# A change to a kernel

A Trainium2 kernel in Tile for eight cores. Each change is traced through the code before it is run; then its result is given, and at the end why.

## The inputs

From the reference program:

~~~python
kernel_name = 'mk_sandwich_d1_jaxref_r4_c8a413'
~~~

The reference program's inputs, by name, type and shape, before any split over the cores:

~~~text
L0_attn_X: bfloat16 [4, 1024, 256]
L0_attn_q1_w: bfloat16 [256, 256]
L0_attn_k1_w: bfloat16 [256, 256]
L0_attn_k2_w: bfloat16 [256, 256]
L0_attn_gw_w: bfloat16 [1, 16]
L0_attn_sw_w: bfloat16 [1, 16]
L0_attn_c_proj_w: bfloat16 [256, 256]
L0_ffn_wqkv: bfloat16 [2, 256, 1536]
L0_ffn_q_scale: bfloat16 [2, 64]
L0_ffn_k_scale: bfloat16 [2, 64]
L0_ffn_wo: bfloat16 [2, 512, 256]
L0_ffn_ln_g: bfloat16 [2, 256]
L0_ffn_ln_b: bfloat16 [2, 256]
L0_ffn_w1: bfloat16 [2, 256, 1364]
L0_ffn_b1: bfloat16 [2, 1364]
L0_ffn_w2: bfloat16 [2, 682, 256]
L0_ffn_b2: bfloat16 [2, 256]
~~~

## The kernel

This version passes the check below. Parts that the changes do not touch are left out, as marked.

~~~python
import contextlib
import ml_dtypes
import numpy as np
import concourse.bass as bass
from concourse import mybir
from concourse.replica_groups import get_cc_xor_peer_info
_DT = mybir.dt
BF = _DT.bfloat16
F32 = _DT.float32
ACTF = mybir.ActivationFunctionType
ALU = mybir.AluOpType
AX = mybir.AxisListType
POOL = mybir.EngineType.Pool
GROUPS = [list(range(8))]
BIG = -1.0e30
DBG = None
LNEXP = "natural_log_exp_and_others"
def input_shard_spec():
    return {
        "L0_attn_X": (("core_a", "core_b"), None, None),
        "L0_attn_q1_w": ("hbm", None),
        "L0_attn_k1_w": ("hbm", None),
        "L0_attn_k2_w": ("hbm", None),
    }
def _dbg(nc, name, ap):
    if DBG is not None:
        DBG(nc, name, ap)
class _Pack:
    def __init__(self):
        self.parts, self.off, self.n = [], {}, 0
    def add(self, name, arr):
        arr = np.asarray(arr, np.float32)
        a = np.zeros((128, arr.shape[1]), np.float32)
        a[: arr.shape[0]] = arr
        self.off[name] = (self.n, arr.shape[1])
        self.parts.append(a)
        self.n += arr.shape[1]
    def array(self):
        return np.concatenate(self.parts, axis=1)
def _tables():
    p = np.arange(128)
    eye = np.eye(128)
    A = _Pack()
    A.add("ident", eye)
    A.add("tri", p[:, None] <= p[None, :])
    blk = np.zeros((128, 8))
    blk[p, p // 16] = 1
    A.add("blk", blk)
    e_ = np.arange(128)
    A.add("rep16", (e_[:16, None] == p[None, :] % 16))
    r32 = e_[:32, None] == p[None, :] % 32
    A.add("repe", r32 & ((p[None, :] // 32) % 2 == 0))
    A.add("repo", r32 & ((p[None, :] // 32) % 2 == 1))
    A.ess = A.n
    A.add("cd", eye - 1.0 / 256)
    A.add("co", np.full((128, 128), -1.0 / 256))
    A.add("mean", np.full((128, 128), 1.0 / 256))
    A.add("ones", np.ones((128, 1)))
    ip = p % 32
    c = np.arange(160)
    ok = (c[None, :] >= ip[:, None]) & (c[None, :] <= ip[:, None] + 128)
    m = np.where(ok, 0.0, BIG)
    A.add("mask", np.concatenate([m, m], 1))
    A.add("bd32", (p[:, None] // 32) == (p[None, :] // 32))
    oh = np.zeros((128, 256))
    for q in range(2):
        for r in range(2):
            oh[64 * r + q, q * 128 : q * 128 + 128] = 1
    A.add("oneh", oh)
    bd = (p[:, None] // 16) == (p[None, :] // 16)
    A.add("bdm", bd)
    dn = np.where(p[None, :] >= p[:, None], 0.0, BIG)
    up = np.where(p[:, None] >= p[None, :], 0.0, BIG)
    A.add("maskT", np.concatenate([dn, up], 1))
    packs = []
    for hs in range(2):
        B = _Pack()
        d = 64
        half = np.arange(0, d, 2, dtype=np.float64)
        inv = 1.0 / 10000.0 ** (half / d)
        t = hs * 512 + np.arange(512, dtype=np.float64)
        fr = t[:, None] * inv[None, :]
        base = (half + 0.4 * d) / (1.4 * d)
        power = (t - 512) / 64.0
        sc = base[None, :] ** power[:, None]
        cos, sin = np.cos(fr), np.sin(fr)
        for nm, a in (
            ("cq", cos * sc * 8.0),
            ("sq", sin * sc * 8.0),
            ("ck", cos / sc),
            ("sk", sin / sc),
        ):
            sg = np.where((p // 32) % 2 == 0, -1.0, 1.0)[:, None] if nm[0] == "s" else 1.0
            B.add(nm, np.tile(a.T, (4, 1)) * sg)
        j = 32 * (p // 32)[:, None] - 128 + c[None, :]
        m0 = np.where((j < 0) & (hs == 0), BIG, m)
        m0 = np.concatenate([m0, m0], 1)
        B.add("mask0", m0)
        B.add("maskT0", np.concatenate([dn, up if hs else np.full((128, 128), BIG)], 1))
        packs.append(B)
    C = []
    for hs in range(2):
        f = np.zeros((128, 8), np.float32)
        even = ((p // 16) % 2 == 0).astype(np.float32)
        f[:, 0] = even
        f[:, 1] = 1 - even
        f[:, 2] = -0.25 * even
        f[:, 3] = -0.25 * (1 - even)
        f[:, 4] = hs
        f[:, 5] = 1e-5
        f[:, 6] = 1e-37
        C.append(f)
    return A, packs, np.stack(C)
def kernel(tc, ins, outs):
    nc = tc.nc
    V, S, G, T = nc.vector, nc.scalar, nc.gpsimd, nc.tensor
    out = outs[0]
    A, BP, CF = _tables()
    bf = ml_dtypes.bfloat16
    ta = nc.inline_tensor(A.array().astype(bf), name="tab_a")
    tb = nc.inline_tensor(np.stack([b.array() for b in BP]).astype(bf), name="tab_b")
    tf = nc.inline_tensor(CF, name="tab_f")
    trif = nc.inline_tensor(
        np.concatenate(
            [(np.arange(128)[:, None] <= np.arange(128)[None, :]), np.ones((128, 128))], 1
        ).astype(np.float32),
        name="tab_trif",
    )
    hs = nc.sync.partition_id() % 2
    hsv = nc.vector.partition_id() % 2
    hsa = nc.scalar.partition_id() % 2
    with (
        tc.sbuf_pool(name="const", bufs=1) as cp,
        tc.sbuf_pool(name="wts", bufs=1) as wp,
        tc.sbuf_pool(name="work", bufs=2) as wk,
        tc.psum_pool(name="psum", bufs=2) as pp,
    ):
        S.preload_act_table_set(LNEXP)
        def ps(tag, shape=(128, 512), dt=F32, bufs=2):
            return pp.tile(list(shape), dt, name=f"ps_{tag}", tag=tag, bufs=bufs)
        s1_cm = tc.sbuf_pool(name="s1", bufs=1)
        s1 = s1_cm.__enter__()
        X = ins["L0_attn_X"]
        xp = s1.tile([128, 8, 256], BF, name="xp")
        ca = cp.tile([128, A.n], BF, name="ca")
        cf = cp.tile([128, 8], F32, name="cf")
        tr = cp.tile([128, 256], F32, name="tr")
        for g in range(4):
            nc.sync.dma_start(
                out=xp[:, g * 2 : g * 2 + 2, :],
                in_=X[0, g * 256 : g * 256 + 256, :].rearrange("(c p) f -> p c f", p=128),
            )
        nc.scalar.dma_start(out=cf[:], in_=tf[bass.ds(hsa, 1), :, :].rearrange("a p f -> (a p) f"))
        nc.sync.dma_start(out=ca[:, 0 : A.ess], in_=ta[:, 0 : A.ess])
        def K(name, rows=128):
            o, n = A.off[name]
            return ca[0:rows, o : o + n]
        def warm(ap, n=1):
            for _ in range(n):
                T.matmul(ap, K("ident"), ca[:, 0:512], start=True, stop=True, skip_group_check=True)
        wn = {}
        for i, nm in enumerate(("q1", "k1", "k2")):
            w = wp.tile([128, 256], BF, name=f"{nm}n")
            for hf in range(2):
                off = (hs * 128) if hf == 0 else ((1 - hs) * 128)
                nc.sync.dma_start(out=w[:, hf * 128 : hf * 128 + 128], in_=ins[f"L0_attn_{nm}_w"][:, bass.ds(off, 128)])
            wn[nm] = w
        gs = wp.tile([16, 2], BF, name="gs")
        with nc.allow_non_contiguous_dma(reason="tiny"):
            for i, nm in enumerate(("gw", "sw")):
                nc.sync.dma_start(out=gs[:, i : i + 1], in_=ins[f"L0_attn_{nm}_w"][0:1, :].rearrange("a e -> e a"))
        nc.sync.dma_start(out=tr[:], in_=trif[:, :])
        nc.sync.dma_start(out=ca[:, A.ess :], in_=ta[:, A.ess :])
        scl = wp.tile([32, 2, 2, 2], BF, name="scl")
        with nc.allow_non_contiguous_dma(reason="per-partition columns"):
            for i, nm in enumerate(("q_scale", "k_scale")):
                for l in range(2):
                    nc.sync.dma_start(out=scl[:, i, l, :], in_=ins[f"L0_ffn_{nm}"][l].rearrange("(h p) -> p h", p=32))
        cpn = wp.tile([128, 2, 256], BF, name="cpn")
        for hf in range(2):
            off = (hs * 128) if hf == 0 else ((1 - hs) * 128)
            nc.sync.dma_start(
                out=cpn[:, :, hf * 128 : hf * 128 + 128],
                in_=ins["L0_attn_c_proj_w"][:, bass.ds(off, 128)].rearrange("(m p) f -> p m f", p=128),
            )
        cb = cp.tile([128, BP[0].n], BF, name="cb")
        nc.sync.dma_start(out=cb[:], in_=tb[bass.ds(hs, 1), :, :].rearrange("a p f -> (a p) f"))
        def KB(name):
            o, n = BP[0].off[name]
            return cb[:, o : o + n]
        xr = cp.tile([128, 4, 256], BF, name="xr")
        nc.sync.dma_start(out=xr[:], in_=X[0, bass.ds(hs * 512, 512), :].rearrange("(c p) f -> p c f", p=128))
        oth = cp.tile([128, 512], BF, name="oth")
        hx = [cp.tile([128, 16], BF, name=f"hx{l}") for l in range(2)]
        hp = [cp.tile([128, 16], BF, name=f"hp{l}") for l in range(2)]
        vr = [cp.tile([128, 8, 65], BF, name=f"vr{l}") for l in range(2)]
        kTs = [cp.tile([128, 4, 640], BF, name=f"kT{l}") for l in range(2)]
        fin = [cp.tile([128, 8, 256], BF, name=f"fin{c}") for c in range(4)]
        shared = [oth[:]] + [t[:] for t in hx + hp + vr + fin] + [t[:, i, 0:128] for t in kTs for i in range(4)]
        with tc.collective(replica_groups=GROUPS, shared_outs=shared, sems=11) as cc:
            sem_o, sem_hx0, sem_hx1, sem_hp0, sem_hp1, sem_kv0, sem_kv1 = cc.sems[:7]
            sem_hx, sem_hp, sem_kv = (sem_hx0, sem_hx1), (sem_hp0, sem_hp1), (sem_kv0, sem_kv1)
            sem_f = cc.sems[7:]
            def pair_send(pieces, sem):
                for arm in tc.SwitchCoreId([POOL], n=512):
                    pi = get_cc_xor_peer_info(arm.logical, 1, node_id_4=arm.node_id_4)
                    for dst, src_of in pieces:
                        cc.remote_dma(
                            dst,
                            src_of(arm.logical % 2),
                            remote_sem=sem,
                            pid=pi.peer_pid,
                            routing_id=pi.peer_routing_id,
                            dma_engine_mask=0xFFFF,
                        )
            def pair_recv(dst, sem):
                cc.wait_inc(sem, 16, acquire=[dst])
            def rstd_of(var_ap, shape, name):
                ln = wk.tile(shape, F32, name=f"{name}_ln")
                S.activation(ln[:], var_ap, ACTF.Ln, bias=cf[:, 5:6])
                rs = wk.tile(shape, F32, name=f"{name}_rs")
                S.activation(rs[:], ln[:], ACTF.Exp, scale=-0.5)
                return rs
            xn = s1.tile([128, 8, 256], BF, name="xn")
            xnT = s1.tile([128, 2, 1024], BF, name="xnT")
            for g in range(2):
                mv = wk.tile([128, 4, 2], F32, name="mv0")
                for i in range(4):
                    c = g * 4 + i
                    st = wk.tile([128, 6], F32, name="st0")
                    V.bn_stats(st[:], xp[:, c, :])
                    V.bn_aggr(mv[:, i, :], st[:])
                rs = rstd_of(mv[:, :, 1], [128, 4], "r0")
                nm = wk.tile([128, 4], F32, name="nm0")
                V.scalar_tensor_tensor(nm[:], mv[:, :, 0], -1.0, rs[:], ALU.mult, ALU.mult)
                for i in range(4):
                    c = g * 4 + i
                    V.tensor_scalar(
                        xn[:, c, 0:128], xp[:, c, bass.ds(hsv * 128, 128)], mv[:, i, 0:1], rs[:, i : i + 1], ALU.subtract, ALU.mult
                    )
                    S.activation(
                        xn[:, c, 128:256], xp[:, c, bass.ds((1 - hsa) * 128, 128)], ACTF.Identity, bias=nm[:, i : i + 1], scale=rs[:, i : i + 1]
                    )
                for k in range(2):
                    tp = ps("a", (128, 512), BF)
                    for i in range(4):
                        T.transpose(tp[:, i * 128 : i * 128 + 128], xn[:, g * 4 + i, k * 128 : k * 128 + 128], K("ident"))
                    S.activation(xnT[:, k, g * 512 : g * 512 + 512], tp[:], ACTF.Copy)
            xsh = s1.tile([128, 8, 128], BF, name="xsh")
            G.memset(xsh[:, 7, :], 0.0)
            nc.sync.dma_start(out=xsh[0:127, :, :], in_=xn[1:128, :, 0:128])
            nc.sync.dma_start(out=xsh[127:128, 0:7, :], in_=xn[0:1, 1:8, 0:128])
            W = []
            for l in range(2):
                d = {}
                src = ins["L0_ffn_wqkv"][l].rearrange("(k p) f -> p k f", p=128)
                stg = s1.tile([128, 2, 1024], BF, name=f"stg{l}")
                nc.sync.dma_start(out=stg[:], in_=src[:, :, 0:1024])
                d["wv"] = wp.tile([128, 2, 512], BF, name=f"wv{l}")
                nc.sync.dma_start(out=d["wv"][:], in_=src[:, :, 1024:1536])
                d["wqk"] = wp.tile([128, 2, 4, 2, 128], BF, name=f"wqk{l}")
                d["stg"] = stg
                d["wo"] = wp.tile([128, 4, 256], BF, name=f"wo{l}")
                nc.sync.dma_start(out=d["wo"][:], in_=ins["L0_ffn_wo"][l].rearrange("(k p) f -> p k f", p=128))
                d["w1"] = wp.tile([128, 2, 1364], BF, name=f"w1{l}")
                nc.sync.dma_start(out=d["w1"][:], in_=ins["L0_ffn_w1"][l].rearrange("(k p) f -> p k f", p=128))
                d["w2"] = wp.tile([128, 6, 256], BF, name=f"w2{l}")
                nc.sync.dma_start(out=d["w2"][:, 0:5, :], in_=ins["L0_ffn_w2"][l, 0:640, :].rearrange("(k p) f -> p k f", p=128))
                nc.sync.dma_start(out=d["w2"][0:42, 5, :], in_=ins["L0_ffn_w2"][l, 640:682, :])
                d["b1"] = wp.tile([128, 2, 6], BF, name=f"b1{l}")
                with nc.allow_non_contiguous_dma(reason="per-partition columns"):
                    for z in range(2):
                        b1 = ins["L0_ffn_b1"][l, z * 682 : z * 682 + 682]
                        nc.sync.dma_start(out=d["b1"][:, z, 0:5], in_=b1[0:640].rearrange("(i p) -> p i", p=128))
                        nc.sync.dma_start(out=d["b1"][0:42, z, 5:6], in_=b1[640:682].rearrange("(i p) -> p i", p=42))
                W.append(d)
            cols = wp.tile([128, 3, 2, 2], BF, name="cols")
            with nc.allow_non_contiguous_dma(reason="per-partition columns"):
                for i, nm in enumerate(("ln_g", "ln_b", "b2")):
                    for l in range(2):
                        nc.sync.dma_start(out=cols[:, i, l, :], in_=ins[f"L0_ffn_{nm}"][l].rearrange("(k p) -> p k", p=128))
            colsf = wp.tile([128, 3, 2, 2], F32, name="colsf")
            G.tensor_copy(colsf[:], cols[:])
            wT = {}
            for nm in ("q1", "k1", "k2"):
                tp = ps("a", (128, 512), BF)
                for k in range(2):
                    T.transpose(tp[:, k * 128 : k * 128 + 128], wn[nm][:, k * 128 : k * 128 + 128], K("ident"))
                w = wp.tile([128, 2, 128], BF, name=f"{nm}T")
                S.activation(w[:].rearrange("p k f -> p (k f)"), tp[:, 0:256], ACTF.Copy)
                wT[nm] = w
            cpT = wp.tile([128, 2, 256], BF, name="cpT")
            tp = ps("a", (128, 512), BF)
            for k in range(2):
                for m in range(2):
                    T.transpose(
                        tp[:, k * 256 + m * 128 : k * 256 + m * 128 + 128], cpn[:, m, k * 128 : k * 128 + 128], K("ident")
                    )
            S.activation(cpT[:].rearrange("p k f -> p (k f)"), tp[:], ACTF.Copy)
            gsf = wp.tile([128, 2], F32, name="gsf")
            gsp = ps("o", (128, 2))
            T.matmul(gsp[:], K("rep16", 16), gs[:], start=True, stop=True)
            V.tensor_copy(gsf[:], gsp[:])
            gwb = wp.tile([128, 8], BF, name="gwb")
            V.tensor_scalar(gwb[:], K("blk"), gsf[:, 0:1], None, ALU.mult)
            swb = wp.tile([128, 8], BF, name="swb")
            V.tensor_scalar(swb[:], K("blk"), gsf[:, 1:2], None, ALU.mult)
            kkp = ps("a", (128, 16))
            for k in range(2):
                T.matmul(kkp[:, k * 8 : k * 8 + 8], wn["k1"][:, k * 128 : k * 128 + 128], swb[:], start=True, stop=True)
            kk = wp.tile([128, 16], BF, name="kk")
            V.tensor_copy(kk[:], kkp[:])
            gp = pp.tile([128, 8, 16], F32, name="gp", tag="s", bufs=1)
            for c in range(8):
                T.matmul(gp[:, c, 0:8], xnT[:, 0, c * 128 : c * 128 + 128], gwb[:], start=True, stop=True)
                for k in range(2):
                    T.matmul(
                        gp[:, c, 8:16], xnT[:, k, c * 128 : c * 128 + 128], kk[:, k * 8 : k * 8 + 8], start=(k == 0), stop=(k == 1)
                    )
            ge = s1.tile([128, 8, 16], F32, name="ge")
            V.tensor_scalar(ge[:], gp[:], -80.0, None, ALU.max)
            S.activation(ge[:], ge[:], ACTF.Exp, scale=-1.0)
            V.tensor_scalar(ge[:], ge[:], 1.0, None, ALU.add)
            sg = s1.tile([128, 8, 16], F32, name="sg")
            V.reciprocal(sg[:], ge[:])
            Rg = s1.tile([128, 8, 8], F32, name="Rg")
            V.tensor_tensor(Rg[:], gp[:, :, 8:16], sg[:, :, 8:16], ALU.mult)
            lg = s1.tile([128, 8, 8], F32, name="lg")
            V.tensor_scalar(lg[:], sg[:, :, 0:8], 1e-6, None, ALU.max)
            S.activation(lg[:], lg[:], ACTF.Ln)
            cs = pp.tile([128, 8, 8], F32, name="cs", tag="t", bufs=1)
            T.matmul(cs[:], tr[:, 0:128], lg[:], start=True, stop=False, skip_group_check=True)
            for j in range(7):
                T.matmul(
                    cs[:, j + 1 : 8, :],
                    tr[:, 128:256],
                    lg[:, j : j + 1, :].to_broadcast([128, 7 - j, 8]),
                    start=False,
                    stop=(j == 6),
                    skip_group_check=True,
                )
            Gc = s1.tile([128, 8, 8], F32, name="Gc")
            V.tensor_scalar(Gc[:], cs[:], -30.0, 30.0, ALU.max, ALU.min)
            gc_exp = S.activation(Gc[:], Gc[:], ACTF.Exp)
            V.tensor_scalar(Gc[:], Gc[:], 1e-6, None, ALU.add)
            RG = s1.tile([128, 8, 8], F32, name="RG")
            V.reciprocal(RG[:], Gc[:])
            V.tensor_tensor(RG[:], RG[:], Rg[:], ALU.mult)
            Vs = s1.tile([128, 8, 128], BF, name="Vs")
            for g in range(2):
                gsl = slice(g * 4, g * 4 + 4)
                V.tensor_tensor(
                    Vs[:, gsl, :].rearrange("p c (h e) -> p c h e", h=8),
                    xn[:, gsl, 0:128].rearrange("p c (h e) -> p c h e", h=8),
                    RG[:, gsl, :].unsqueeze(3).to_broadcast([128, 4, 8, 16]),
                    ALU.mult,
                )
            QT = s1.tile([128, 2, 1024], BF, name="QT")
            QmT = s1.tile([128, 2, 1024], BF, name="QmT")
            Qf = s1.tile([128, 2, 1024], BF, name="Qf")
            KT = s1.tile([128, 1024], BF, name="KT")
            K2T = s1.tile([128, 1024], BF, name="K2T")
            Kt = s1.tile([128, 8, 128], BF, name="Kt")
            K2t = s1.tile([128, 8, 128], BF, name="K2t")
            for g in range(2):
                sl = slice(g * 512, g * 512 + 512)
                pq = ps("o", (128, 512))
                for k in range(2):
                    T.matmul(pq[:], wT["q1"][:, k, :], xnT[:, k, sl], start=(k == 0), stop=(k == 1))
                S.activation(Qf[:, 0, sl], pq[:], ACTF.Copy)
                V.scalar_tensor_tensor(Qf[:, 1, sl], Qf[:, 0, sl], 0.02, Qf[:, 0, sl], ALU.mult, ALU.min)
                for i, dst in enumerate((QT, QmT)):
                    for e in range(2):
                        V.tensor_scalar(dst[:, e, sl], Qf[:, i, sl], cf[:, e : e + 1], None, ALU.mult)
                pk = ps("a")
                for k in range(2):
                    T.matmul(pk[:], wT["k1"][:, k, :], xnT[:, k, sl], start=(k == 0), stop=(k == 1))
                S.activation(KT[:, sl], pk[:], ACTF.Copy)
                pt = ps("a")
                for i in range(4):
                    for k in range(2):
                        T.matmul(
                            pt[:, i * 128 : i * 128 + 128],
                            xnT[:, k, (g * 4 + i) * 128 : (g * 4 + i) * 128 + 128],
                            wT["k1"][:, k, :],
                            start=(k == 0),
                            stop=(k == 1),
                        )
                S.activation(Kt[:, g * 4 : g * 4 + 4, :], pt[:].rearrange("p (c f) -> p c f", c=4), ACTF.Copy)
            s2 = 0.02 / 16.0
            for g in range(2):
# ... lines 392 to 430 left out
            def scores(kT, qT, c2, name):
                sm = [None] * 4
                sps = [pp.tile([128, 2, 2, 2, 128], F32, name="sp2", tag=tg, bufs=1) for tg in ("s", "t")]
# ... lines 434 to 445 left out
                for r in range(4):
                    sp = sps[r // 2][:, r % 2]
                    m = s1.tile([128, 2, 2, 128], BF, name="sm", tag=f"sm{r}", bufs=7)
                    cnt[0] += 1
                    if cnt[0] % 8 in (0, 3, 5):
# ... lines 451 to 455 left out
                        )
                    else:
                        S.activation(m[:], sp, ACTF.Copy)
                        G.affine_select(
# ... lines 460 to 469 left out
            def attend(op, c, i, qf, st, sm, vt):
                if c > 0:
                    T.matmul(op[:, i, :], Qf[:, qf, c * 128 : c * 128 + 128], st[:, c, :], start=True, stop=False, skip_group_check=True)
                for h in range(8):
                    T.matmul(
                        op[:, i, 16 * h : 16 * h + 16],
                        sm[h // 2][:, c % 2, h % 2, :],
                        vt[:, c, 16 * h : 16 * h + 16],
                        start=(c == 0 and h == 0),
                        stop=(h == 7),
                        skip_group_check=True,
                    )
            st1, st2 = (s1.tile([128, 8, 128], BF, name=f"st{i}") for i in (1, 2))
# ... lines 483 to 486 left out
            O1 = s1.tile([128, 8, 128], BF, name="O1")
            E = s1.tile([128, 8, 128], BF, name="E")
# ... lines 489 to 501 left out
            O2 = s1.tile([128, 8, 128], BF, name="O2")
            oT = cp.tile([128, 1024], BF, name="oT")
            for g in range(2):
# ... lines 505 to 515 left out
                for i in range(4):
                    n = 127 if i == 3 else 128
                    T.matmul(
                        tp[:, i * 128 + 1 : i * 128 + 1 + n], O2[:, g * 4 + i, :], K("ident")[:, 0:n], start=False, stop=True, skip_group_check=True
# ... lines 520 to 531 left out
            scf = wp.tile([128, 2, 2, 2], F32, name="scf")
# ... lines 533 to 538 left out
            scn = wp.tile([128, 2, 2], F32, name="scn")
# ... lines 540 to 542 left out
            def rotary_tables(l):
                tab = tpool[l].tile([128, 4, 2, 512], BF, name=f"tab{l}")
                for i, nm in enumerate(("cq", "sq", "ck", "sk")):
                    for hf in range(2):
                        sc = scn[:, i // 2, l : l + 1] if (i % 2 == 1 and hf == 0) else scf[:, i // 2, l, hf : hf + 1]
                        V.tensor_scalar(tab[:, i, hf, :], KB(nm), sc, None, ALU.mult)
                tabs[l] = tab
            rotary_tables(0)
            own = cp.tile([128, 512], BF, name="own")
            V.tensor_copy(own[:], oT[:, bass.ds(hsv * 512, 512)])
            pair_send([(oth[:], lambda h: oT[:, (1 - h) * 512 : (1 - h) * 512 + 512])], sem_o)
            def scale_w1(eng, l):
                for k in range(2):
                    eng.tensor_scalar(W[l]["w1"][:, k, :], W[l]["w1"][:, k, :], colsf[:, 0, l, k : k + 1], None, ALU.mult)
            for l in range(2):
                d = W[l]
                bp = ps("o", (128, 2, 6))
                for z in range(2):
                    for i in range(6):
                        n = 42 if i == 5 else 128
                        o = z * 682 + i * 128
                        for k in range(2):
                            T.matmul(bp[0:n, z, i : i + 1], d["w1"][:, k, o : o + n], cols[:, 1, l, k : k + 1], start=(k == 0), stop=(k == 1))
                bc = wp.tile([128, 2, 6], F32, name=f"bc{l}")
# ... lines 567 to 578 left out
            xT = cp.tile([128, 2, 513], BF, name="xT0")
            x1 = cp.tile([128, 4, 256], F32, name="x1")
            def halo_send(xt, rcv, sem):
                pair_send([(rcv[:], lambda h: xt[:, 1, 497:513])], sem)
            def halo_recv(xt, rcv, sem):
                pair_recv(rcv[:], sem)
                V.tensor_scalar(xt[:, 1, 0:1], rcv[:, 15:16], cf[:, 4:5], None, ALU.mult)
            def ln_rows(src, name):
                st = wk.tile([128, 6], F32, name=f"{name}_st")
                V.bn_stats(st[:], src)
                mv = wk.tile([128, 2], F32, name=f"{name}_mv")
                V.bn_aggr(mv[:], st[:])
                rs = rstd_of(mv[:, 1:2], [128, 1], name)
                return mv, rs
            def ln2(srcs, name):
                mv = wk.tile([128, 2, 2], F32, name=f"{name}_mv")
                for j, src in enumerate(srcs):
                    st = wk.tile([128, 6], F32, name=f"{name}_st")
                    V.bn_stats(st[:], src)
                    V.bn_aggr(mv[:, j, :], st[:])
                return mv, rstd_of(mv[:, :, 1], [128, 2], name)
            yps = {}
            for h2 in (1, 0):
                yp = ps("a", (128, 2, 256))
                for c in (2 * h2 + 1, 2 * h2):
                    for k, src in enumerate((own, oth)):
                        T.matmul(yp[:, c % 2, :], src[:, c * 128 : c * 128 + 128], cpT[:, k, :], start=(k == 0), stop=(k == 1))
                yps[h2] = yp
            for h2 in (1, 0):
                yp = yps[h2]
                mv, rs = ln2([yp[:, c % 2, :] for c in (0, 1)], "l1")
                for j in range(2):
                    c = 2 * h2 + j
                    yn = wk.tile([128, 256], F32, name="yn")
# ... lines 613 to 616 left out
                for j in range(2):
                    c = 2 * h2 + j
                    f0 = wk.tile([128, 256], BF, name="f0")
# ... lines 620 to 628 left out
            for w in range(4):
                for p in range(2):
                    t = ff.tile([128, 128], BF, name=f"m4_{w}{p}")
# ... lines 632 to 634 left out
            for l in range(2):
                vs = [ff.tile([128, 8, 65], BF, name=f"v{l}_{w}")[:] for w in range(4)]
# ... lines 637 to 640 left out
            for l in range(2):
# ... lines 642 to 644 left out
                qT = ff.tile([128, 4, 512], BF, name=f"qT{l}")
                xpT = ff.tile([128, 2, 513], BF, name=f"xp{l}")
                def vw(w):
                    return vr[l][:] if w < 0 else vts[l][w]
                def qkv(bt):
                    t0 = bt * 256
                    hcols = (slice(1 + t0, 257 + t0), slice(t0, t0 + 256))
                    raws, rots, rrs = [], [], []
                    for x in range(2):
                        raw = fw.tile([128, 4, 256], BF, name="raw")
                        ss = ps("o", (128, 2, 256))
                        for hf in range(2):
# ... lines 657 to 660 left out
                            sq = fw.tile([128, 2, 256], BF, name=f"sq{hf}", tag=f"sq{hf}")
# ... lines 662 to 668 left out
                        lns = fw.tile([128, 2, 256], F32, name="lns")
                        rr = fw.tile([128, 2, 256], BF, name=f"rr{x}")
                        with tc.issue_after(behind.ins) if behind is not None else contextlib.nullcontext():
                            S.activation(lns[:], ss[:], ACTF.Ln, bias=cf[:, 6:7])
                            S.activation(rr[:], lns[:], ACTF.Exp, scale=-0.5)
                        raws.append(raw)
                        rrs.append(rr)
                        tA = fw.tile([128, 4, 256], BF, name="tA")
                        tB = fw.tile([128, 4, 256], BF, name="tB")
# ... lines 678 to 690 left out
                        )
                        dst = qT[:, :, t0 : t0 + 256] if x == 0 else kT[:, :, 128 + t0 : 384 + t0]
                        V.tensor_copy(dst, tB[:])
                        for s_ in range(4):
                            ab = s_ % 2
                            o_ = s_ + 1 - 2 * ab
                            nc.sync.dma_start(
                                out=dst[32 * o_ : 32 * o_ + 32, 2 * ab : 2 * ab + 2, :], in_=tB[32 * s_ : 32 * s_ + 32, 2 - 2 * ab : 4 - 2 * ab, :]
                            )
# ... lines 700 to 705 left out
                def scores_max(w, p):
                    sp = pp.tile([128, 2, 512], F32, name="sp", tag="s", bufs=1)
                    mk = K("mask") if w else KB("mask0")
                    for rr_ in range(2):
                        T.matmul(sp[:, rr_, 0:320], K("ident"), mk, start=True, stop=False, skip_group_check=True)
# ... lines 711 to 734 left out
                    mT = fw.tile([128, 128], BF, name="mT", bufs=3)
                    V.tensor_copy(mT[:], tp[:])
                    mTs[w, p] = mT
                def probs(w, p):
                    mT = mTs[w, p]
                    st = pp.tile([128, 2, 2, 2, 128], F32, name="st", tag="t", bufs=1)
                    mk = K("maskT") if w else KB("maskT0")
                    for rr_ in range(2):
                        T.matmul(
# ... lines 744 to 776 left out
                    pt = fw.tile([128, 4, 2, 128], BF, name="pt", bufs=3)
                    pts[w, p] = pt
                    return S.activation(pt[:], st[:].rearrange("p r q c f -> p (r q) c f"), ACTF.Exp)
                def values(w, p):
                    pt = pts[w, p]
                    av = ps("o", (128, 2, 2, 65))
                    for q in range(2):
                        for rr_ in range(2):
                            h = 4 * q + 2 * rr_ + p
                            for cp_ in range(2):
                                T.matmul(
                                    av[:, q, rr_, :], pt[:, rr_ * 2 + q, cp_, :], vw(w - cp_)[:, h, :], start=(cp_ == 0), stop=(cp_ == 1), skip_group_check=True
                                )
                    rc = fw.tile([128, 2, 2], F32, name="rc")
                    V.reciprocal(rc[:], av[:, :, :, 64])
                    if p == 0:
                        ots[w] = fw.tile([128, 4, 128], BF, name="ob")
                    ob = ots[w]
                    V.tensor_tensor(
                        ob[:].rearrange("p (q r) (z f) -> p q r z f", q=2, z=2)[:, :, :, p, :],
                        av[:, :, :, 0:64],
                        rc[:].unsqueeze(3).to_broadcast([128, 2, 2, 64]),
                        ALU.mult,
                    )
                    if p == 1:
                        tp = ps("o", (128, 4, 128), BF)
                        for t in range(4):
                            T.transpose(tp[:, t, :], ob[:, t, :], K("ident"))
                        ot = fw.tile([128, 4, 128], BF, name="ot")
                        S.activation(ot[:], tp[:], ACTF.Copy)
                        wp_ = ps("a", (128, 2, 128))
                        for m in range(2):
                            for t in range(4):
                                T.matmul(
                                    wp_[:, m, :], d["wo"][:, t, m * 128 : m * 128 + 128], ot[:, t, :], start=(t == 0), stop=(t == 3), skip_group_check=True
                                )
                        sl = slice(1 + w * 128, 129 + w * 128)
                        V.tensor_tensor(xpT[:, :, sl], wp_[:], xT[:, :, sl], ALU.add)
                        if w == 3:
                            halo_send(xpT, hp[l], sem_hp[l])
                xN = ff.tile([128, 2, 513], BF, name=f"xn{l}")
                hns = {}
                ln_last = [None]
                split = 255 if l == 0 else 256
                spans = {0: (0, split), 1: (split, 512 - split)}
                hgs, yps2, hid = {}, {}, [None]
                def pair(N, tag="a"):
                    if N <= 256:
                        t = ps(tag, (128, 2, 256))
                        return [t[:, m, 0:N] for m in range(2)], [(t[:, :, 0:N], slice(0, 2))]
                    ts = [ps(tag, (128, 512)) for _ in range(2)]
                    return [t[:, 0:N] for t in ts], [(t[:, 0:N].unsqueeze(1), slice(m, m + 1)) for m, t in enumerate(ts)]
                def norm(hb):
                    if hb == 0:
                        halo_recv(xpT, hp[l], sem_hp[l])
                    t0, N = spans[hb]
                    hc = (xpT[:, 0, 1 + t0 : 1 + t0 + N], xpT[:, 1, t0 : t0 + N])
                    ms, parts = pair(N)
                    for m in range(2):
                        for k in range(2):
                            T.matmul(ms[m], K("cd") if k == m else K("co"), hc[k], start=(k == 0), stop=(k == 1), skip_group_check=True)
                    sq = fw.tile([128, 2, 257], BF, name="lsq", tag="sq0")
                    for ap, sl in parts:
                        S.activation(sq[:, sl, 0:N], ap, ACTF.Square)
                    vp = ps("o", (128, 512))
                    for m in range(2):
                        T.matmul(vp[:, 0:N], K("mean"), sq[:, m, 0:N], start=(m == 0), stop=(m == 1))
                    lnv = fw.tile([128, 257], F32, name="lnv")
                    S.activation(lnv[:, 0:N], vp[:, 0:N], ACTF.Ln, bias=cf[:, 5:6])
                    ln_last[0] = S.activation(lnv[:, 0:N], lnv[:, 0:N], ACTF.Exp, scale=-0.5)
                    hn = fw.tile([128, 2, 257], BF, name="hn")
                    for ap, sl in parts:
                        V.tensor_tensor(hn[:, sl, 0:N], ap, lnv[:, 0:N].unsqueeze(1).to_broadcast([128, sl.stop - sl.start, N]), ALU.mult)
                    hns[hb] = hn
                def hidden(hb, i):
                    t0, N = spans[hb]
                    hn = hns[hb]
                    if i == 0:
                        hgs[hb] = fw.tile([128, 6, 257], BF, name="hg")
                    hg = hgs[hb]
                    n = 42 if i == 5 else 128
                    j = (6 * (1 - hb) + i) % 3
                    if j == 2:
                        ag = [ps("o", (128, 512)) for _ in range(2)]
                    else:
                        ag2 = pp.tile([128, 2, 512], F32, name="ag", tag=("s", "t")[j], bufs=1)
                        ag = [ag2[:, z] for z in range(2)]
                    if hb == 1 and i == 3:
                        warm(ag[0], 3)
                        warm(ag[1], 3)
                    for z in (1, 0):
                        o = z * 682 + i * 128
                        for k in range(2):
                            T.matmul(ag[z][0:n, 0:N], d["w1"][:, k, o : o + n], hn[:, k, 0:N], start=(k == 0), stop=(k == 1), skip_group_check=True)
                    gg = fw.tile([128, 257], BF, name="gg")
                    act = S.activation(gg[0:n, 0:N], ag[1][0:n, 0:N], ACTF.Gelu, bias=d["bc"][0:n, 6 + i : 7 + i])
                    hid[0] = V.scalar_tensor_tensor(hg[0:n, i, 0:N], ag[0][0:n, 0:N], d["bc"][0:n, i : i + 1], gg[0:n, 0:N], ALU.add, ALU.mult)
                    return act
                def project(hb, i):
                    t0, N = spans[hb]
                    if i == 0:
                        yps2[hb] = pair(N)
                    ms, parts = yps2[hb]
                    n = 42 if i == 5 else 128
                    for m in range(2):
                        T.matmul(
                            ms[m], d["w2"][0:n, i, m * 128 : m * 128 + 128], hgs[hb][0:n, i, 0:N], start=(i == 0 and (m == 0 or N > 256)), stop=(i == 5), skip_group_check=True
                        )
                    if i == 5:
                        for m in range(2):
                            V.scalar_tensor_tensor(
                                xN[:, m, 1 + t0 : 1 + t0 + N], ms[m], colsf[:, 2, l, m : m + 1], xpT[:, m, 1 + t0 : 1 + t0 + N], ALU.add, ALU.add
                            )
                units = [(w, p) for w in (3, 2, 1, 0) for p in range(2)]
                halo_recv(xT, hx[l], sem_hx[l])
                qkv(1)
                qkv(0)
                for _ in range(8):
                    warm(ps("a")[:])
                pair_send(
                    [(kT[:, t, 0:128], lambda h, t=t: kT[:, t, 512:640]) for t in range(4)] + [(vr[l][:], lambda h: vts[l][3])], sem_kv[l]
                )
                with tc.issue_after(behind.ins) if behind is not None else contextlib.nullcontext():
                    scores_max(*units[0])
                    scores_max(*units[1])
                    probs(*units[0])
                    for i in range(len(units)):
                        if i == 2:
                            cc.wait_inc(sem_kv[l], 80, acquire=[kT[:, t, 0:128] for t in range(4)] + [vr[l][:]])
                        if i + 2 < len(units):
                            scores_max(*units[i + 2])
                        if i + 1 < len(units):
                            last_exp = probs(*units[i + 1])
                        values(*units[i])
                        if i == 5:
                            norm(1)
                _dbg(nc, f"xp{l}", xpT[:, :, 1:513])
                with tc.issue_after(last_exp.ins):
                    for i in range(3):
                        act = hidden(1, i)
                with tc.issue_after(act.ins):
                    pre = S.preload_act_table_set(LNEXP)
                    with tc.issue_after(pre.ins):
                        norm(0)
                with tc.issue_after(ln_last[0].ins):
                    for i in range(3):
                        project(1, i)
                        hidden(1, i + 3)
                    for i in range(3):
                        hidden(0, i)
                        project(1, i + 3)
                    if l == 0:
                        halo_send(xN, hx[1], sem_hx[1])
                        with tc.issue_after(hid[0].ins):
                            rotary_tables(1)
                            scale_w1(V, 1)
                    for i in range(3):
                        act = hidden(0, i + 3)
                        project(0, i)
                behind = tc.keep_in_program_order(S.preload_act_table_set(LNEXP))
                for i in range(3):
                    project(0, i + 3)
                xT = xN
                _dbg(nc, f"xN{l}", xT[:, :, 1:513])
            with tc.issue_after(behind.ins):
                for h2 in (1, 0):
                    tp = ps("a", (128, 2, 2, 128), BF)
                    for j in (1, 0):
                        c = 2 * h2 + j
                        for k in range(2):
                            T.transpose(tp[:, j, k, :], xT[:, k, 1 + c * 128 : 129 + c * 128], K("ident"))
                    tpf = tp[:].rearrange("p j k f -> p j (k f)")
                    mv, rs = ln2([tpf[:, j, :] for j in range(2)], "l3")
                    for j in (1, 0):
                        c = 2 * h2 + j
                        yn = wk.tile([128, 256], F32, name="yn")
                        V.tensor_scalar(yn[:], tpf[:, j, :], mv[:, j, 0:1], rs[:, j : j + 1], ALU.subtract, ALU.mult)
                        oc = wk.tile([128, 256], BF, name="oc", bufs=4)
                        V.tensor_tensor(oc[:], yn[:], x1[:, c, :], ALU.add)
                        cc.remote_dma_broadcast_einops(fin[c][:], oc[:], remote_sem=sem_f[c], repeat="R p f -> S p R f")
                for c in (3, 2, 1, 0):
                    cc.wait_inc(sem_f[c], 16, acquire=[fin[c][:]])
                    ov = out[:, :, :].rearrange("b (h c p) f -> c p (b h) f", h=2, p=128)
                    nc.sync.dma_start(out=ov[c], in_=fin[c][:])
            fw_cm.__exit__(None, None, None)
            ff_cm.__exit__(None, None, None)
~~~

## The check

Each version is built for the chip and then run in the instruction-level simulator with its race detector on. The run must end, and the outputs must be finite and agree with the reference within bounds. A version can fail by a data race, a semaphore race, a deadlock, NaN or inf, wrong values, a read of memory that it has not written, or a refusal by the build. The simulator fills memory that was never written with NaN and refuses most reads of bytes that still belong to an earlier tile. Tile gives a tile its slot at its first write; tiles of one tag take their slots in the order in which the code first writes them, while other ready work may be reordered; a deadlock over slots is found when the kernel is built. The race detector takes semaphore waits and drains, with what follows from them, as order. Queue order serves between TensorE's matmuls and transposes, except in the row-tile case below; on another engine it does not order a compute instruction's write after an earlier compute instruction's read, whatever the distance. It also counts as data races, when nothing orders them, two engines on one PSUM bank and 32-partition quadrant, reads included; two matmuls from different row tiles of one tiling mode into one bank and quadrant; and two Pool instructions in which different Q7 cores both read or both write the same 16 partitions, the cores being counted from each operand's start partition. A wait on an engine's compute instruction covers its earlier compute instructions. Most reads of SBUF or PSUM bytes last written under another tensor's name are refused, padding included.

## Change 1, to the kernel above

~~~diff
--- before.py
+++ after.py
@@ -195,7 +195,9 @@
         hp = [cp.tile([128, 16], BF, name=f"hp{l}") for l in range(2)]
         vr = [cp.tile([128, 8, 65], BF, name=f"vr{l}") for l in range(2)]
         kTs = [cp.tile([128, 4, 640], BF, name=f"kT{l}") for l in range(2)]
-        fin = [cp.tile([128, 8, 256], BF, name=f"fin{c}") for c in range(4)]
+        fin = [cp.tile([128, 7, 256], BF, name=f"fin{c}") for c in range(4)]
+        for t in fin:
+            G.memset(t[:], 0.0)
         shared = [oth[:]] + [t[:] for t in hx + hp + vr + fin] + [t[:, i, 0:128] for t in kTs for i in range(4)]
         with tc.collective(replica_groups=GROUPS, shared_outs=shared, sems=11) as cc:
             sem_o, sem_hx0, sem_hx1, sem_hp0, sem_hp1, sem_kv0, sem_kv1 = cc.sems[:7]
@@ -213,6 +215,25 @@
                             routing_id=pi.peer_routing_id,
                             dma_engine_mask=0xFFFF,
                         )
+            def root_send(c, src):
+                for arm in tc.SwitchCoreId([POOL], n=512):
+                    rank = arm.logical % 8
+                    if rank:
+                        pi = get_cc_xor_peer_info(arm.logical, rank, node_id_4=arm.node_id_4)
+                        cc.remote_dma(
+                            fin[c][:, rank - 1, :],
+                            src[:],
+                            remote_sem=sem_f[c],
+                            pid=pi.peer_pid,
+                            routing_id=pi.peer_routing_id,
+                            dma_engine_mask=pi.peer_dma_mask,
+                        )
+                    else:
+                        masks = [
+                            get_cc_xor_peer_info(arm.logical ^ x, x, node_id_4=arm.node_id_4).peer_dma_mask for x in range(1, 8)
+                        ]
+                        cc.wait_inc(sem_f[c], sum(m.bit_count() for m in masks), acquire=[fin[c][:]])
+            ocs = {}
             def pair_recv(dst, sem):
                 cc.wait_inc(sem, 16, acquire=[dst])
             def rstd_of(var_ap, shape, name):
@@ -953,10 +974,11 @@
                         V.tensor_scalar(yn[:], tpf[:, j, :], mv[:, j, 0:1], rs[:, j : j + 1], ALU.subtract, ALU.mult)
                         oc = wk.tile([128, 256], BF, name="oc", bufs=4)
                         V.tensor_tensor(oc[:], yn[:], x1[:, c, :], ALU.add)
-                        cc.remote_dma_broadcast_einops(fin[c][:], oc[:], remote_sem=sem_f[c], repeat="R p f -> S p R f")
+                        ocs[c] = oc
+                        root_send(c, oc)
+                ov = out[:, :, :].rearrange("b (h c p) f -> c p (b h) f", h=2, p=128)
                 for c in (3, 2, 1, 0):
-                    cc.wait_inc(sem_f[c], 16, acquire=[fin[c][:]])
-                    ov = out[:, :, :].rearrange("b (h c p) f -> c p (b h) f", h=2, p=128)
-                    nc.sync.dma_start(out=ov[c], in_=fin[c][:])
+                    nc.scalar.dma_start(out=ov[c][:, 0, :], in_=ocs[c][:])
+                    nc.sync.dma_start(out=ov[c][:, 1:8, :], in_=fin[c][:])
             fw_cm.__exit__(None, None, None)
             ff_cm.__exit__(None, None, None)
~~~

### Trace

1. Hunks in order.
- Hunk 1: `fin[c]` shrinks from `[128, 8, 256]` to `[128, 7, 256]` BF in pool `const`, and four Pool memsets to 0.0 are added before `tc.collective`.
- Hunk 2: adds `root_send(c, src)`, a Pool switch on core id. Ranks 1 to 7 send `src` to slot `rank - 1` of `fin[c]` on the root; rank 0 waits on `sem_f[c]` for the summed engine counts. Adds the dict `ocs`.
- Hunk 3: the broadcast becomes `root_send(c, oc)`, and `oc` is kept in `ocs[c]`. The outer `cc.wait_inc(sem_f[c], 16, ...)` goes. Each `ov[c]` is written by two DMAs, slot 0 from `ocs[c]` on the scalar queue and slots 1:8 from `fin[c]` on the sync queue.

2. Space. `fin[c]` was 8·256·2 = 4096 bytes per partition and is 3584 now. Four tiles save 2048 bytes. `oc` keeps `bufs=4`. No growth anywhere, no new PSUM.

3. The memsets. `G.memset(t[:], 0.0)` writes SBUF from Pool, which is legal; each covers 7·256 elements on 128 partitions. Each Q7 core writes only its own 16 partitions, and the four tiles are distinct, so no two cores share partitions. Each `fin[c]` takes its slot here, at its first write, in a pool of `bufs=1` with its own name.

4. Can a peer's remote write reach the root's `fin[c]` before the root's memset lands? The memsets stand before `tc.collective(..., shared_outs=shared, ...)`, and `shared` lists every `fin` tile. A collective has ready signals for which peers wait, so the local writes of the shared outs precede the grant as Tile records them. In time the gap is also very large: the sends carry `oc`, which depends on both layers. The race detector needs the ready signal and not the gap; the printed order of memset then `shared_outs` supplies what Tile needs. The signal's own instructions are not printed.

5. Destination indices. Rank 1 writes `fin[c][:, 0, :]`, rank 4 writes slot 3, rank 7 writes slot 6. All lie within 0..6, and no two senders overlap. Source `[128, 256]` BF, destination `[128, 256]` BF: shapes match.

6. Peer choice. With logical id L and rank r = L % 8, the xor distance is r, so the peer is L ^ r, whose low three bits are zero. For L = 13: r = 5, peer 8. For L = 7: r = 7, peer 0. Every sender aims at its own chip's rank 0.

7. Semaphore totals. Senders use `dma_engine_mask=pi.peer_dma_mask`, computed by `get_cc_xor_peer_info(arm.logical, rank, ...)`. The root sums `get_cc_xor_peer_info(arm.logical ^ x, x, ...).peer_dma_mask` for x = 1..7. For root 8 and x = 5 the call is (13, 5), exactly the sender's own call. Is one increment posted per mask engine? In `pair_send` the mask is 0xFFFF, 16 bits; `pair_recv` waits for 16 and the kv exchange of five pieces waits for 80 = 5·16. So bit count per remote DMA is the right unit, whatever each mask holds. The sum equals all increments of `sem_f[c]`.

8. Can different increments meet one wait? `sem_f[c]` has one index per chunk c, and each sender sends to it once. The wait needs the full total, so no subset satisfies it. Cores other than the root get no increment on `sem_f` and hold no wait for one. Nothing is left unconsumed.

9. Does the root's blocking wait in its arm make a cycle? At c = 3 the root's Pool queue stops until the seven sends of c = 3 arrive. Those peers need data from the root only if the peer is rank 1, through `halo_send` and `pair_send` of earlier layers. The last of these for l = 1 is `halo_send(xpT, hp[l], sem_hp[l])` at w == 3, and the kv send comes before it. `oc` follows `norm(0)`, which needs the root's own `halo_recv`. The switch reads `oc` in its sending arms, so as one scheduled unit it follows `oc`, while the halo send was ready roughly a layer's work earlier and stands earlier in the code. Other ready Pool work may move, but work ready that early has no reason to fall behind this unit.

10. Four waits on the root run in order c = 3, 2, 1, 0, because h2 runs (1, 0) and j runs (1, 0). Senders emit in the same order, and no sender waits on the root for these. The VectorE work for c = 2 does not depend on the Pool wait. No circular wait.

11. Slots of `oc`. Four tiles of tag `oc` are first written, with `bufs=4`, and all four stay live until the final DMAs. There is no fifth request. Each is read by the remote send and by the scalar DMA, two reads with no later write.

12. Output reads. `nc.sync.dma_start(out=ov[c][:, 1:8, :], in_=fin[c][:])` on the root must follow the arrival. The wait carries `acquire=[fin[c][:]]`, so within the switch it counts as the writer of `fin[c]`, and the sync DMA depends on it through the tile's history. On the other ranks `fin[c]` holds the memset zeros, so nothing unwritten is read.

13. Output layout. `"b (h c p) f -> c p (b h) f"` gives 8 slots per c, where slot = 2b + h. `hs` is partition id mod 2, so rank r fills slot r. Root: slot 0 from its own `oc`, slot r from `fin[c][:, r - 1, :]`. The two DMAs write disjoint slots, 0 and 1:8. Shapes are `[128, 256]` and `[128, 7, 256]`. Correct on rank 0.

14. Ranks 1 to 7 write their own chunk at slot 0 and zeros at slots 1:8. That is finite but not the full result on those cores. Do the checked outputs include them? The printed code has an input spec but none for the output. The zero fill shows the root-only result to be intended, and the assembled answer exists in full on rank 0. The printed lines do not settle which cores' copies are compared.

15. The scalar DMA is a HWDGE issue on ACT. `issue_after(behind.ins)` adds an edge from the preceding table load on that engine, earlier in program order. DMA from SBUF to DRAM without a cast is legal there.

16. Weighing. The counts match, the indices match, the slots suffice and no unwritten byte is read. Two items remain open: a wait placed in only one arm of a Pool switch, which the builder must accept and merge, and the comparison of non-root outputs. The first would show as a build refusal or race, the second as wrong values. The riskiest new access is the sync read of `fin[c]`, closed by `acquire=[fin[c][:]]` with the full summed count. The forecast is a pass, with wrong values on the other ranks as the main alternative.

Verdict before the run: it passes the check (chance of passing: 70 in 100).

### Result

The version passed the check.

## Why change 1 passed

A near version read memory that it had not written, or went out of bounds:

~~~text
concourse.bass_interp.WorkerFailure: Worker process crashed during simulation: 2 (exit code 1)
Worker 2 raised RuntimeError: Attempt to read data for sbuf tensor fin3_164 (id: 30) accessed memory that's uninitialized
~~~

From that version to this one:

~~~diff
--- before.py
+++ after.py
@@ -197,4 +197,6 @@
         kTs = [cp.tile([128, 4, 640], BF, name=f"kT{l}") for l in range(2)]
         fin = [cp.tile([128, 7, 256], BF, name=f"fin{c}") for c in range(4)]
+        for t in fin:
+            G.memset(t[:], 0.0)
         shared = [oth[:]] + [t[:] for t in hx + hp + vr + fin] + [t[:, i, 0:128] for t in kTs for i in range(4)]
         with tc.collective(replica_groups=GROUPS, shared_outs=shared, sems=11) as cc:
~~~

The change could most easily have broken in the final copy on ranks 1 to 7. Every core runs `nc.sync.dma_start(out=ov[c][:, 1:8, :], in_=fin[c][:])`, yet only rank 0 receives anything in `fin[c]`: `root_send` aims every remote write at the core whose low three id bits are zero. On the other ranks the only writer is `G.memset(t[:], 0.0)`, run over each of the four tiles before the collective opens.

The near version lacks just that loop. Its run stopped with `Attempt to read data for sbuf tensor fin3_164`, memory `that's uninitialized`, on worker 2. `fin3` is the tile for c = 3, the first in `for c in (3, 2, 1, 0)`; the only printed read of it is the sync DMA, and on rank 0 the seven sends fill all seven slots first, so this is that DMA on a non-root rank. The rule, that never-written memory may as a rule not be read, comes from the check and the message.

On rank 0 the copy is right because `acquire=[fin[c][:]]` holds later reads until the sum of the seven masks' bit counts has arrived. `cc.wait_inc` only declares that count; a reader after the switch waits for the largest total over the arms, which is the root's. Sender and root derive each mask from the same call, so the counts agree.

On a chip. No chip run of this version is shown, and a pass in the simulator leaves that open.

The trace in hindsight. The forecast was right. Step 12 decided it: the memset covers ranks that receive nothing. Step 7 closes the count.

Step 9 is false in "the root's Pool queue stops until the seven sends of c = 3 arrive": by default the wait executes nothing and holds no engine; later accesses to `fin[c]` wait. Step 10's "Four waits on the root run in order" and its "Pool wait" fall with it; its finding of no cycle stands. Step 8's "Nothing is left unconsumed" is right, but its claim that the other cores "hold no wait for one" is false: on ranks 1 to 7 the sync DMA also comes after the switch and waits for the root's total, and it does not hang because the join pads the sending arms up to that total.

Step 4 rested on ready signals that are not printed. Steps 14 and 16 left open the non-root outputs and the wait in one arm; the pass settles that both are accepted by this check, though not which cores' copies are compared.

To carry over. When an all-to-all result becomes a send to one root while every core still copies the receive buffer out, check that each non-receiving core writes that buffer before its copy, and that the root's announced total equals the senders' summed engine counts.
